# A change to a kernel

A Trainium2 kernel in raw Bass. Each change is traced through the code before it is run; then its result is given, and at the end why.

## The inputs

From the reference program:

~~~python
kernel_name = 'mk_gnn_resnorm_d4_gnn_r8_03eb74'
~~~

The reference program's inputs, by name, type and shape:

~~~text
x: float32 [1250, 1024]
src: int32 [21250]
dst: int32 [21250]
edge_type_8: int32 [21250]
L0_gnn_W: float32 [1024, 1024]
L0_gnn_b: float32 [1024]
L1_gnn_W_self0: float32 [1024, 1024]
L1_gnn_W_neigh0: float32 [1024, 1024]
L1_gnn_b0: float32 [1024]
L1_gnn_W_self1: float32 [1024, 1024]
L1_gnn_W_neigh1: float32 [1024, 1024]
L1_gnn_b1: float32 [1024]
L2_gnn_rms_w: float32 [1024]
L2_gnn_W_down: float32 [1024, 256]
L2_gnn_Wl: float32 [256, 256]
L2_gnn_Wr: float32 [256, 256]
L2_gnn_att: float32 [4, 64]
L2_gnn_W_up: float32 [256, 1024]
L3_gnn_weight: float32 [8, 1024, 1024]
L3_gnn_root: float32 [1024, 1024]
L3_gnn_bias: float32 [1024]
L3_gnn_w_gate: float32 [2048, 1024]
L3_gnn_b_gate: float32 [1024]
~~~

## The kernel

This version passes the check below. Parts that the changes do not touch are left out, as marked.

~~~python
from contextlib import ExitStack
import concourse.bass as bass
from concourse import mybir
F32 = mybir.dt.float32
F32R = mybir.dt.float32r
F16 = mybir.dt.float16
I32 = mybir.dt.int32
U16 = mybir.dt.uint16
ALU = mybir.AluOpType
ACT = mybir.ActivationFunctionType
AX = mybir.AxisListType
N = 1250
D = 1024
NT = 10
EP = 128
ET = 167
E_LAST = 41
NREL = 8
ROWS = [128] * 9 + [98]
CH = [(0, 418), (418, 416), (834, 416)]
TPAD = 1280
LN_EPS = 1e-5
RMS_EPS = 1e-6
NEG = -3.0e38
XS = 1024.0
WHOLE = 1.5 * 2.0 ** 23
KB = 1024
# ... lines 28 to 34 stand in the diff
YS = 56.0
BH = 2 * NBR
NS, NU = 16, 4
NSLAB = 12
X_LOADS = [("x", 7), *(("w", k) for k in range(8)), *(("x", p) for p in range(6, -1, -1))]
HS = 1024 * YS
NMX = 48
FOLD = [range(4 * n - 4, 4 * n) if 0 < n < 3 else range(8 + 104 * (n - 3) // 14, 8 + 104 * (n - 2) // 14) if 2 < n < 17 else range(0)
        for n in range(20)]
ONE_HOT = [range(0, E_LAST), range(E_LAST, 85), range(85, 129), range(129, ET)]
TALL = [NT] * BH
def behind(t):
    return min(max(int((t - 6) / (4.3 * NB)), 0), LAST_B)
SPLIT_SLAB = [behind(0 if q < NS else 52.5 * (q // 8 - 1) + 5.3 * (q % 8 // 2 + 1) + 3) for q in range(16 * NBR)]
COUNTED = [range(t, min(t + 14, ET)) for t in range(0, ET, 14)]
GROUPS, GT = 51, 4
TILES = GROUPS * GT
NPAD = TILES * 128
FAR = 1 << 20
SOON = 112
NGB, NUB, NYB, NOH, NZX, NLW = 6, 5, 3, 4, 3, 4
LATE_SET = (0, 0, 0, 0, 1, 0)
BESIDE_BUILD = {3: 0, 4: 1, 5: 2, 6: 3}
# ... lines 58 to 66 left out
class Signal:
    counted = False
    def __init__(self, h, step=1):
        self.h, self.step, self.n, self.at, self.total = h, step, 0, {}, 0
    def tick(self, *key):
        self.n += self.step
        self.at[key] = self.n
        return self.h, self.step
    def __call__(self, *key):
        return self.h, self.at[key] if Signal.counted else self.at.get(key, 0)
    def now(self):
        return self.h, self.n
class Banks:
# ... lines 80 to 90 left out
    def empty(self, *key):
        return self.out[self.former[key]] if Signal.counted else self.out[None]
    def at(self, *key):
        return self.tiles[self.of.get(key, 0)]
    def taken_out(self, signal, *key):
        h, step = signal.tick("bank", *key)
        self.out[key] = signal.now()
        return h, step
# ... lines 99 to 101 left out
    def wait_ge(self, h, v):
        if v > self.seen.get(h, 0):
            self.seen[h] = v
            self.e.wait_ge(h, v)
# ... lines 106 to 113 left out
def dedupe_groups(t0, n):
    return [list(range(g, min(g + 4, t0 + n))) for g in range(t0, t0 + n, 4)]
SPANS = [(0, 6), (6, 17), *((t0, min(t0 + 17, ET)) for t0 in range(17, ET, 17))]
SPAN_OF = [span for span in SPANS for t in range(*span)]
DUP0 = [[(ts, slice(t0, t1) if ts[-1] == t1 - 1 else None) for ts in dedupe_groups(t0, t1 - t0)] for t0, t1 in SPANS]
SPANS_FIRST = len(SPANS) - 3
def program(nc, x, xt, src, dst, ety, w0, b0, ws0, wn0, bb0, ws1, wn1, bb1, rmsw, wdown, wl, wr, att, wup, wupt,
            wslab, wroot, bias, wgx, wgu, bgate, out):
    ctx = ExitStack()
    with ctx:
        def at(name, shape, dt, kb):
            return nc.alloc_sbuf_tensor_at(name, shape, dt, offset=BASE + int(kb * KB))
        def dram(name, shape, dt=F32):
            return nc.dram_tensor(name, shape, dt, kind="Internal").ap()
        T0 = [dram(f"T0_{i}", (TPAD, N), U16) for i in range(3)]
# ... lines 129 to 135 left out
        EM = dram("EM", (TPAD, N * 4))
# ... lines 137 to 146 left out
        def steps(name):
            s = Signal(ctx.enter_context(nc.semaphore(name)))
            signals.append(s)
            return s
        def landed(name):
            s = Signal(ctx.enter_context(nc.semaphore(name)), 16)
            signals.append(s)
            return s
        P, V, A, G = steps("tensor_done"), steps("vector_done"), steps("scalar_done"), steps("gpsimd_done")
        edges, types, t0_fill0, b_in = landed("edges"), landed("types"), landed("t0_fill0"), landed("b_in")
        paced = [landed(f"paced{i}") for i in range(2)]
# ... lines 158 to 161 left out
        oh_in, rows_y = [landed(f"oh_in{i}") for i in range(NOH)], [landed(f"rows_y{i}") for i in range(NGB)]
        slab_in, bd_out = [landed(f"slab_in{i}") for i in range(NSLAB // 3)], landed("bd_out")
        x_in, x1_out = [landed(f"x_in{i}") for i in range(NX)], [landed(f"x1_out{i}") for i in range(NX)]
        w_in, t_out = [landed(f"w_in{i}") for i in range(2)], [landed(f"t_out{i}") for i in range(5)]
        t_in, h_in = [landed(f"t_in{i}") for i in range(5)], [landed(f"h_in{i}") for i in range(NL)]
        z_in, x2_out = [landed(f"z_in{i}") for i in range(NZ)], [landed(f"x2_out{i}") for i in range(NZ)]
        rf_in, vf_out = [landed(f"rf_in{i}") for i in range(6)], [landed(f"vf_out{i}") for i in range(3)]
        up_in = landed("up_in")
        ww_in = [[landed(f"ww_in{layer}{i}") for i in range(2)] for layer in range(2)]
        wd_in, wlr_in, xl_out, ed_out = landed("wd_in"), landed("wlr_in"), landed("xl_out"), landed("ed_out")
        slab_w, u_out = [landed(f"slab_w{i}") for i in range(6)], [landed(f"u_out{i}") for i in range(NU)]
        u_in, v_in = [landed(f"u_in{i}") for i in range(NUB)], [landed(f"v_in{i}") for i in range(2)]
        y_out, x3_out = [landed(f"y_out{i}") for i in range(NYB)], [landed(f"x3_out{i}") for i in range(2)]
        rows_in, em_put = [landed(f"rows_in{i}") for i in range(NG)], landed("em_put")
        dg_in = landed("dg_in")
        em_in = [landed(f"em_in{i}") for i in range(3)]
        wu_in, x2_in, bg_in = landed("wu_in"), landed("x2_in"), landed("bg_in")
        sx_in = landed("sx_in")
        late_in, zx_out = [landed(f"late_in{i}") for i in range(NLW)], [landed(f"zx_out{i}") for i in range(NZX)]
        xr_in = [landed(f"xr_in{i}") for i in range(3)]
        zx_in, out_put = [landed(f"zx_in{i}") for i in range(3)], [landed(f"out_put{i}") for i in range(3)]
        pairs = [ctx.enter_context(nc.psum_tensor(f"ps{i}", [128, 1024], F32)) for i in range(4)]
        psum = Banks([pairs[i // 2][:, 512 * (i % 2):512 * (i % 2) + 512] for i in range(8)], P.h)
# ... lines 185 to 191 stand in the diff
        times = at("times", [EP, ET], U16, 16.4375)
        adr = at("adr", [EP, 2, ET], I32, 10.375)
        cg = at("cg", [EP, ET], F32, 9)
        dg = at("dg", [128, NT], F32, 17.96875)
        ef = at("ef", [EP, 3, ET], F32, 11.75)
        key = at("key", [EP, 2, ET], F32, 13.75)
        dup = at("dup", [EP, 2, ET], F32, 15.125)
        tt = [at(f"tt{i}", [128, 256], F32, 11.75 + i) for i in range(5)]
        trash_i = at("trash_i", [128, 2], I32, 17.5)
        trash = at("trash", [128, 2], F32, 17.53125)
        onesf = at("onesf", [128, 2], F32, 17.59375)
        rw = at("rw", [128, 8], F32, 17.625)
        brel = at("brel", [128, 8], F32, 17.65625)
        bg = at("bg", [128, 8], F32, 17.6875)
        ident16 = at("ident16", [128, 128], F16, 17.71875)
        deg = at("deg", [128, 10], F32, 17.96875)
        dis = at("dis", [128, 10], F32, 18.03125)
        dinv = at("dinv", [128, 10], F32, 18.09375)
        rms = at("rms", [128, 10], F32, 18.15625)
        t10 = at("t10", [128, 10], F32, 18.21875)
        mvb = at("mvb", [128, NT, 2], F32, 18.28125)
        rsd = at("rsd", [128, NT], F32, 18.375)
# ... lines 214 to 231 left out
        slab = [at(f"slab{i}", [128, N], U16, O + 80 + 2.5 * i) for i in range(NSLAB)]
        step_i = at("step_i", [128, 64], I32, 1)
        step = at("step", [128, 64], F32, 1.25)
        own = at("own", [128, 4], F32, 2.84375)
# ... lines 236 to 257 left out
        dgp = at("dgp", [128, NT, 4], F32, O + 143.75)
# ... lines 259 to 335 left out
        which = [at(f"which{i}", [128, GT, 128], F16, 1 + i) for i in range(2)]
# ... lines 337 to 356 left out
        def tensor(pe):
# ... lines 358 to 367 left out
            def equal_keys(n, ts, room=5):
# ... lines 369 to 372 left out
                for m, t in enumerate(ts):
                    o = ps[0:EP, EP * m:EP * m + EP]
                    pe.matmul(o, ends16[:, 1, t:t + 1].broadcast_to([EP, EP]), nodes16[0:EP, 0:EP], start=True, stop=False)
                    i = pe.matmul(o, ends16[:, 0, t:t + 1].broadcast_to([EP, EP]), ident16[0:EP, 0:EP], start=False, stop=True)
                i.then_inc(*P.tick("eq", n, ts[0]))
            def degrees(c):
                if c == 0:
                    psum.take("degs", b=4)
                    w.wait_ge(*psum.empty("degs"))
                w.wait_ge(*V("oh", c))
                for m, t in enumerate(ONE_HOT[c]):
                    r = EP if c == 0 else EP - 1
                    i = pe.matmul(psum.at("degs")[0:32, 0:40], ohb[0:r, m, :], oha[0:r, m, :], start=(t == 0),
                                  stop=(t == ET - 1))
                i.then_inc(*P.tick("degs", c))
# ... lines 388 to 395 left out
            def project(n):
# ... lines 397 to 401 left out
                w.wait_ge(*paced[m % 2]("load", m))
                w.wait_ge(*paced[(m - 1) % 2]("load", m - 1))
# ... lines 404 to 411 left out
                        ps = psum.take("fold", g, m, b=5 + (2 * g + m) % 3)
                        w.wait_ge(*psum.empty("fold", g, m))
                    ps, t = psum.at("fold", g, m), sf[q % 6]
                    pe.matmul(ps[:, :], ups[:, 0, k, c], t[:, 0, :], start=(k == 0), stop=False)
                    pe.matmul(ps[:, :], ups[:, 0, k, c], t[:, 1, :], start=False, stop=False)
                    i = pe.matmul(ps[:, :], ups[:, 1, k, c], t[:, 0, :], start=False, stop=(k == 7))
                    if k == 7:
                        i.then_inc(*P.tick("fold", g, m))
                    elif m == 1:
                        i.then_inc(*P.tick("sf", q))
                if k == 7:
                    P.at["sf", q] = P.n
            for groups in DUP0[:SPANS_FIRST]:
                for ts, _ in groups:
                    equal_keys(0, ts)
            ps = psum.take("wmean", n=5)
            w.wait_ge(*up_in("up"))
            w.wait_ge(*psum.empty("wmean"))
            sum_of(ps[:, 0:256], [(onesf[:, 0:1].broadcast_to([128, 128]), upt[:, k, :]) for k in range(8)]).then_inc(*P.tick("wmean"))
            for n in range(20):
                project(n)
                if n < 3:
                    for ts, _ in DUP0[SPANS_FIRST + n]:
# ... lines 435 to 443 stand in the diff
                    pe.matmul(ps[:, 0:40], spread[:, :], dct[:, :], start=True, stop=True).then_inc(*P.tick("dega"))
                for q in FOLD[n]:
                    fold(q)
            def turn_rows(stage, i, tile):
                r = ROWS[i]
                for h in range(2):
                    ps = psum.take(stage, i, h)
                    w.wait_ge(*psum.empty(stage, i, h))
                    turn(ps, [(ps[:, 128 * m:128 * m + r], tile[0:r, 512 * h + 128 * m:512 * h + 128 * m + 128],
                               ident[0:r, 0:r]) for m in range(4)]).then_inc(*P.tick(stage, i, h))
            def first_layer(i, j, k):
                r = ROWS[i]
                ps = psum.at("z", i, j)
                for q, y in enumerate((yhi, ylo)):
                    ins = pe.matmul(ps[0:r, :], bp[0:ROWS[k], k, 128 * i:128 * i + r],
                                    y[0:ROWS[k], k, 512 * j:512 * j + 512], start=(k == 0 and q == 0),
                                    stop=(k == NT - 1 and q == 1))
                if k == NT - 1:
                    ins.then_inc(*P.tick("z", i, j))
            for i in range(4):
                for j in range(2):
                    psum.take("z", i, j)
            for k in range(NT):
# ... lines 467 to 478 left out
            def spread_weights(layer):
# ... lines 480 to 482 left out
                pe.matmul(ps[:, 0:2], wl_[0:2, layer, 2:3].broadcast_to([2, 128]), ident[0:2, 0:2], start=True, stop=True).then_inc(
# ... lines 484 to 519 left out
            for layer in range(2):
                for q in range(4):
# ... lines 522 to 540 left out
                    if layer == 0 and q == 1:
# ... lines 542 to 544 left out
                        pe.matmul(ps[:, 0:NBR], smx[0:NBR, NREL:].broadcast_to([NBR, 128]), ident[0:NBR, 0:NBR], start=True,
                                  stop=True).then_inc(*P.tick("bsc"))
                    if layer == 0 and q == 1:
# ... lines 548 to 551 left out
                        pe.matmul(ps[:, 16:16 + NT], onesf[:, 0:1].broadcast_to([128, 128]), rtot[:, :], start=True,
# ... lines 553 to 562 left out
                    if layer == 1 and q == 2:
# ... lines 564 to 566 left out
                        pe.matmul(ps[:, 0:1], wdm[0:1, 1:2].broadcast_to([1, 128]), ident[0:1, 0:1], start=True,
# ... lines 568 to 710 left out
            pe.matmul(ps[:, 0:3], smx[0:3, NREL:].broadcast_to([3, 128]), ident[0:3, 0:3], start=True,
# ... lines 712 to 768 left out
        def rsqrt(dve, w, y, v, t, *key):
            w.wait_ge(*A("sqrt", *key))
            dve.reciprocal(y, y).then_inc(*V.tick())
            w.wait_ge(*V.now())
            dve.tensor_tensor(t, v, y, ALU.mult).then_inc(*V.tick())
            w.wait_ge(*V.now())
            dve.tensor_tensor(t, t, y, ALU.mult).then_inc(*V.tick())
            w.wait_ge(*V.now())
            dve.tensor_scalar(out=t, in0=t, scalar1=-0.5, scalar2=1.5, op0=ALU.mult, op1=ALU.add).then_inc(*V.tick())
            w.wait_ge(*V.now())
            dve.tensor_tensor(y, y, t, ALU.mult).then_inc(*V.tick("rsqrt", *key))
        def rstd(dve, w, stage, i0, i1):
# ... lines 781 to 783 left out
            rsqrt(dve, w, rsd[:, i0:i1], vpe[:, i0:i1], nmr[:, i0:i1], stage, i0)
# ... lines 785 to 790 left out
        def vector(dve):
# ... lines 792 to 839 left out
            def low_fold(q):
# ... lines 841 to 843 left out
                dve.tensor_reduce(out=wmx[:, q:q + 1], in_=rf[q % 6][:, :], axis=AX.X, op=ALU.max,
# ... lines 845 to 867 left out
            def cell_hot(c):
                t0, n = COUNTED[c][0], len(COUNTED[c])
                if c == 0:
                    w.wait_ge(*t0_fill0("t0"))
                    w.wait_ge(*paced[0]("t0", 1))
                    w.wait_ge(*paced[1]("t0", 2))
# ... lines 874 to 877 left out
                for to, v, width in ((cell_a, key, 128), (cell_b, cnt, 80)):
                    dve.tensor_tensor(to[:, 0:n, :], v[:, 1, t0:t0 + n, None].broadcast_to([EP, n, width]),
                                      wide[:, None, 0:width].broadcast_to([EP, n, width]), ALU.is_equal).then_inc(
# ... lines 881 to 887 left out
            def sources():
                dve.tensor_reduce(out=own[:, :], in_=ident[:, :].rearrange("p (m b) -> p m b", m=4), axis=AX.X,
                                  op=ALU.add).then_inc(*V.tick())
                dve.tensor_copy(spread[:, :].rearrange("p (m b) -> p m b", m=4),
                                ident[0:32, None, 0:32].broadcast_to([32, 4, 32])).then_inc(*V.tick())
# ... lines 893 to 899 left out
                w.wait_ge(*V.now())
                dve.tensor_scalar(out=sab[:, 1, :], in0=sab[:, 1, :], scalar1=WHOLE, scalar2=None, op0=ALU.subtract).then_inc(
                    *V.tick())
                w.wait_ge(*V.now())
                dve.scalar_tensor_tensor(out=sab[:, 0, :], in0=sab[:, 1, :], scalar=-32.0, in1=sab[:, 0, :], op0=ALU.mult,
                                         op1=ALU.add).then_inc(*V.tick())
            def one_hot(c):
                t0, n = ONE_HOT[c][0], len(ONE_HOT[c])
                if c > 0:
                    w.wait_ge(*P("degs", c - 1))
                w.wait_ge(*V.now())
                for to, m, width in ((oha, 1, 40), (ohb, 0, 32)):
                    dve.tensor_tensor(to[:, 0:n, :], sab[:, m, t0:t0 + n, None].broadcast_to([EP, n, width]),
                                      step[:, None, 0:width].broadcast_to([EP, n, width]), ALU.is_equal).then_inc(
                        *V.tick("oh", c))
            def largest_piece(layer, j):
                w.wait_ge(*ww_in[layer][j % 2](j))
                dve.tensor_reduce(out=wm[layer][:, j:j + 1], in_=ww_[layer][j % 2][:, :, :], axis=AX.XY, op=ALU.max,
                                  apply_absolute_value=True).then_inc(*V.tick("wm", layer, j))
            def largest_of(layer):
                w.wait_ge(*V.now())
                dve.tensor_reduce(out=wl_[:, layer, 0:2], in_=wm[layer][:, :].rearrange("p (n j) -> p n j", n=2), axis=AX.X,
                                  op=ALU.max).then_inc(*V.tick("wl", layer))
# ... lines 923 to 929 stand in the diff
            w.wait_ge(*P("wmean"))
            dve.tensor_scalar(out=wmean[:, :], in0=psum.at("wmean")[:, 0:256], scalar1=1.0 / D, scalar2=None,
                              op0=ALU.mult).then_inc(*psum.taken_out(V, "wmean"))
            w.wait_ge(*V.now())
            dve.tensor_tensor(upt[:, :, :], upt[:, :, :], wmean[:, None, :].broadcast_to([128, 8, 256]),
                              ALU.subtract).then_inc(*V.tick("upt"))
            cells()
            def low_y(i):
                r = ROWS[i]
                for j in range(2):
                    c = slice(512 * j, 512 * j + 512)
                    w.wait_ge(*A("yhi", i, j))
                    dve.scalar_tensor_tensor(out=ylo[0:r, i, c], in0=yraw[0:r, i, c], scalar=dis[0:r, i:i + 1],
                                             in1=yhi[0:r, i, c].bitcast(F32), op0=ALU.mult,
                                             op1=ALU.subtract).then_inc(*V.tick("y", i, j))
            def add_slabs(k):
                r, s0, s1 = ROWS[k], slab[3 * k % NSLAB], slab[(3 * k + 1) % NSLAB]
                w.wait_ge(*slab_in[k % (NSLAB // 3)](k))
                dve.tensor_tensor(s0[0:r, :], s0[0:r, :], s1[0:r, :], ALU.add).then_inc(*V.tick("slab1", k))
            def whole_slab(k):
                r, s0, s2 = ROWS[k], slab[3 * k % NSLAB], slab[(3 * k + 2) % NSLAB]
                w.wait_ge(*V("slab1", k))
                if k == 1:
                    w.wait_ge(*P("fold", 2 * NFR - 1, 1))
                if k == 4:
                    for f in vf_out:
                        w.wait_ge(*f("last"))
                if k == 8:
                    w.wait_ge(*ct_out("ct"))
                dve.scalar_tensor_tensor(out=bp[0:r, k, :], in0=s0[0:r, :], scalar=1.0, in1=s2[0:r, :], op0=ALU.mult,
                                         op1=ALU.add, accum_out=dinv[0:r, k:k + 1]).then_inc(*V.tick("slab02", k))
                w.wait_ge(*V.now())
                blk = bp[0:r, k, 128 * k:128 * k + r]
                dve.tensor_tensor(blk, blk.bitcast(F32), ident[0:r, 0:r], ALU.add).then_inc(*V.tick("bp", k))
            for n in range(20):
                if n == 1:
                    w.wait_ge(*A("ups"))
                    dve.tensor_tensor(ups[:, 1, :, :], upt[:, :, :], ups[:, 0, :, :].bitcast(F32), ALU.subtract).then_inc(
                        *V.tick("ups"))
                for q in FOLD[n]:
                    low_fold(q)
                if n == 17:
                    w.wait_ge(*V.now())
                    dve.tensor_reduce(out=smx[:, 0:NBR], in_=wmx[:, :].rearrange("p (r q) -> p r q", r=NBR), axis=AX.X,
                                      op=ALU.max).then_inc(*V.tick("wmx"))
                    w.wait_ge(*V.now())
                    largest_of(0)
# ... lines 977 to 982 stand in the diff
                    for ts, columns in DUP0[SPANS_FIRST + n]:
                        equal_keys(0, ts, columns)
                if 2 <= n < 10:
                    for j in (2 * n - 4, 2 * n - 3):
                        largest_piece(0, j)
                if 2 <= n < 14:
                    cell_hot(n - 2)
                if n == 15:
# ... lines 991 to 1010 stand in the diff
                    add_slabs(k)
                    whole_slab(k)
                low_y(k)
            w.wait_ge(*V("bp", 9))
            dve.tensor_scalar(out=dinv[:, 0:9], in0=dinv[:, 0:9], scalar1=1.0, scalar2=None, op0=ALU.max).then_inc(*V.tick())
            dve.tensor_scalar(out=dinv[0:98, 9:10], in0=dinv[0:98, 9:10], scalar1=1.0, scalar2=None,
                              op0=ALU.max).then_inc(*V.tick())
            w.wait_ge(*V.now())
            dve.reciprocal(dinv[:, 0:9], dinv[:, 0:9]).then_inc(*V.tick())
            dve.reciprocal(dinv[0:98, 9:10], dinv[0:98, 9:10]).then_inc(*V.tick("dinv"))
            def turned_rows(stage, i):
                r = ROWS[i]
                for h in range(2):
                    pv = four(psum.at(stage, i, h), r)
                    s = (slice(None), slice(4 * h, 4 * h + 4), slice(128 * i, 128 * i + r))
                    w.wait_ge(*A(stage, i, h))
                    t = psum.taken_out(V, stage, i, h)
                    V.at[stage, i] = V.n
                    if stage in ("x2T", "x3T"):
                        to = (x16 if stage == "x2T" else x3t)
                        f, c = slice(4 * h, 4 * h + 4), slice(128 * i, 128 * i + r)
                        dve.scalar_tensor_tensor(out=to[:, f, 1, c], in0=pv, scalar=XS, in1=to[:, f, 0, c], op0=ALU.mult,
# ... lines 1033 to 1036 left out
            def largest_over_rows(layer):
                w.wait_ge(*P("wl", layer))
                dve.tensor_reduce(out=wl_[0:2, layer, 2:3], in_=psum.at("wl", layer)[0:2, 0:128], axis=AX.X, op=ALU.max).then_inc(
# ... lines 1040 to 1073 left out
            for i in range(NT):
                r, a = ROWS[i], i % NX
                w.wait_ge(*x_in[a](i))
                for j in range(2):
                    c = slice(512 * j, 512 * j + 512)
                    w.wait_ge(*P("z", i, j))
                    dve.scalar_tensor_tensor(out=zt[a][0:r, c], in0=psum.at("z", i, j)[0:r, :], scalar=dis[0:r, i:i + 1],
# ... lines 1081 to 1140 left out
            def edge_places(q, i):
# ... lines 1142 to 1160 left out
                elif (q, i) == (0, 3):
                    dve.tensor_tensor(member[:, :, :], e_bkt[:, None, :].broadcast_to([EP, NT, ET]),
                                      step[:, 0:NT, None].broadcast_to([EP, NT, ET]), ALU.is_equal).then_inc(*V.tick())
# ... lines 1164 to 1197 left out
                elif (q, i) == (1, 1):
                    w.wait_ge(*V.now())
                    dve.tensor_tensor(rank[:, :, :], rank[:, :, :], offs[:, :, None].broadcast_to([EP, NT, ET]), ALU.add).then_inc(
# ... lines 1201 to 1204 left out
                elif (q, i) == (1, 3):
                    w.wait_ge(*V.now())
                    dve.tensor_reduce(out=e_pos[:, :], in_=rank[:, :, :].rearrange("p i t -> p t i"), axis=AX.X, op=ALU.add).then_inc(
# ... lines 1208 to 1217 left out
                elif (q, i) == (1, 5):
                    dve.tensor_tensor(past[:, :, :], step[0:1, 0:GROUPS, None].broadcast_to([1, GROUPS, NT]),
                                      gend[0:1, None, :].broadcast_to([1, GROUPS, NT]), ALU.is_ge).then_inc(*V.tick())
                    w.wait_ge(*V.now())
                    dve.tensor_reduce(out=tile_f[:, :], in_=past[:, :, :], axis=AX.X, op=ALU.add).then_inc(*V.tick())
# ... lines 1223 to 1260 left out
            for layer in range(2):
# ... lines 1262 to 1266 left out
                for q in range(4):
# ... lines 1268 to 1284 left out
                    if layer == 0 and q == 0:
                        w.wait_ge(*P("bmx"))
                        dve.tensor_reduce(out=smx[0:NBR, NREL:], in_=psum.at("bmx")[0:NBR, 0:128], axis=AX.X, op=ALU.max).then_inc(
# ... lines 1288 to 1302 left out
                    for i in range(NT):
                        if layer == 0:
# ... lines 1305 to 1310 left out
                            if (q, i) == (1, 9):
                                w.wait_ge(*b_in("bb0"))
                                dve.tensor_reduce(out=wl_[:, 0, 3:4], in_=bc[:, :], axis=AX.X, op=ALU.max,
                                                  apply_absolute_value=True).then_inc(*V.tick())
                        else:
                            finish_outer(q, i)
                            if (q, i) == (0, 0):
                                w.wait_ge(*wd_in("wd"))
                                dve.tensor_tensor(wd[:, :, :], wd[:, :, :], rw[:, :, None].broadcast_to([128, 8, 256]),
                                                  ALU.mult).then_inc(*V.tick())
                            if (q, i) == (0, 2):
                                w.wait_ge(*V.now())
                                dve.tensor_reduce(out=wdm[:, 0:1], in_=wd[:, :, :], axis=AX.XY, op=ALU.max,
                                                  apply_absolute_value=True).then_inc(*V.tick("wdm"))
                            if (q, i) == (1, 0):
                                w.wait_ge(*P("wdm"))
                                dve.tensor_reduce(out=wdm[0:1, 1:2], in_=psum.at("wdm")[0:1, 0:128], axis=AX.X, op=ALU.max).then_inc(
# ... lines 1328 to 1348 left out
            dve.tensor_tensor(t10[:, :], rsd[:, :], rsd[:, :], ALU.mult).then_inc(*V.tick())
            w.wait_ge(*V.now())
            dve.tensor_tensor(t10[:, :], t10[:, :], mvb[:, :, 1], ALU.mult).then_inc(*V.tick())
            w.wait_ge(*V.now())
            dve.tensor_scalar(out=vpe[:, :], in0=t10[:, :], scalar1=RMS_EPS, scalar2=None, op0=ALU.add).then_inc(*V.tick("rmsv"))
            w.wait_ge(*V.now())
            w.wait_ge(*em_fill("em"))
            for i in range(NT):
                turned_rows("x2T", i)
                if i == 5:
                    rsqrt(dve, w, rms[:, :], vpe[:, :], t10[:, :], "rms")
# ... lines 1360 to 1388 left out
            for i0, i1 in ((0, 5), (5, 9), (9, 10)):
# ... lines 1390 to 1399 left out
                dve.tensor_tensor(zz_, zz_, atb[0:r, None, :].broadcast_to([r, m, 256]), ALU.mult).then_inc(*V.tick())
                w.wait_ge(*V.now())
                dve.tensor_reduce(out=ed[0:r, i0:i1, :].rearrange("p m h -> p (m h)"),
                                  in_=zz_.rearrange("p m (h d) -> p (m h) d", h=4), axis=AX.X, op=ALU.add).then_inc(*V.tick())
# ... lines 1404 to 1408 left out
                dve.tensor_tensor(ed[0:r, i0:i1, :], ed[0:r, i0:i1, :], dg[0:r, i0:i1, None].broadcast_to([r, m, 4]),
# ... lines 1410 to 1418 left out
            dve.tensor_reduce(out=yscale[:, 0:1], in_=sbw[:, 1, :], axis=AX.X, op=ALU.max).then_inc(*V.tick())
            def largest(j):
                w.wait_ge(*sx_in(j))
                dve.tensor_reduce(out=wmx2[:, j:j + 1], in_=sx[:, :], axis=AX.X, op=ALU.max,
# ... lines 1423 to 1426 left out
            for b, t0 in enumerate(range(0, ET, NB)):
                a, m = b % NG, min(NB, ET - t0)
                left, right, to = gl[a], gr[a], ee[:, t0:t0 + m, :].rearrange("p m h -> p (m h)")
# ... lines 1430 to 1440 left out
                dve.tensor_reduce(out=to, in_=left[:, 0:m, :].rearrange("p m (h d) -> p (m h) d", h=4), axis=AX.X,
# ... lines 1442 to 1444 left out
                dve.tensor_tensor(ee[:, t0:t0 + m, :], ee[:, t0:t0 + m, :], cg[:, t0:t0 + m, None].broadcast_to([EP, m, 4]),
# ... lines 1446 to 1452 left out
            dve.tensor_reduce(out=smx[:, 0:3], in_=wmx2[:, :].rearrange("p (r q) -> p r q", q=16), axis=AX.X,
                              op=ALU.max).then_inc(*V.tick("smx"))
            V.at["s8",] = V.n
            def maxima0(h):
                r = ROWS[0]
                w.wait_ge(*em_in[0](0))
                dve.tensor_reduce(out=mx[0:r, 0, h:h + 1], in_=eb[0][0:r, :, h], axis=AX.X, op=ALU.max,
                                  negate=True).then_inc(*V.tick("mx", 0, h))
            def maxima(i, part):
# ... lines 1462 to 1470 left out
                else:
# ... lines 1472 to 1478 left out
                    dve.tensor_reduce(out=mx[0:r, a, :], in_=m3[0:r, :, :].rearrange("p s h -> p h s"), axis=AX.X, op=ALU.max,
                                      negate=True).then_inc(*t)
            def normalise(i):
# ... lines 1482 to 1490 left out
                dve.tensor_tensor(gn[0:r, i, :].rearrange("p (h d) -> p h d", h=4), pv[:, :, 0:64],
                                  rd[0:r, a, :, None].broadcast_to([r, 4, 64]), ALU.mult).then_inc(*t)
# ... lines 1493 to 1551 left out
            dve.tensor_reduce(out=smx[0:3, NREL:], in_=psum.at("smx")[0:3, 0:128], axis=AX.X, op=ALU.max).then_inc(
# ... lines 1553 to 1681 left out
        def scalar(act):
# ... lines 1683 to 1705 left out
            act.dma_start(ei[EP - 1:EP, 1, 0:E_LAST], dst[whole:whole + E_LAST].rearrange("(p t) -> p t", p=1)).then_inc(
                *edges.tick())
            act.dma_start(ei[0:EP - 1, 2, :], ety[0:whole].rearrange("(p t) -> p t", t=ET)).then_inc(*types.tick())
            act.dma_start(ei[EP - 1:EP, 2, 0:E_LAST], ety[whole:whole + E_LAST].rearrange("(p t) -> p t", p=1)).then_inc(
                *types.tick("types"))
            w.wait_ge(*paced[0]("t0", 1))
            act.dma_start(upt[:, :, :], wupt).then_inc(*up_in.tick("up"))
            for q in range(5):
                load_fold(q)
            w.wait_ge(*V("upt"))
            copy(ups[:, 0, :, :], upt[:, :, :], "ups")
            for q in range(16 * NFR):
                if q >= 6:
                    w.wait_ge(*P("sf", q - 6))
                w.wait_ge(*rf_in[q % 6](q))
                copy(sf[q % 6][:, 0, :], rf[q % 6][:, :], "rf", q)
                if q + 5 < 16 * NFR:
                    load_fold(q + 5)
                if q % 8 == 3 and q > 8:
                    put_fold(q // 8 - 1)
            put_fold(2 * NFR - 1)
            for f in vf_out:
# ... lines 1728 to 1733 stand in the diff
                    c = slice(512 * j, 512 * j + 512)
                    act.mul(yhi[0:r, i, c], yraw[0:r, i, c], dis[0:r, i:i + 1]).then_inc(*A.tick("yhi", i, j))
            def turned_rows(stage, i, split):
                r = ROWS[i]
                for h in range(2):
                    pv = four(psum.at(stage, i, h), r)
                    s = (slice(None), slice(4 * h, 4 * h + 4), slice(128 * i, 128 * i + r))
                    w.wait_ge(*P(stage, i, h))
                    if stage in ("x2T", "x3T"):
                        to = (x16 if stage == "x2T" else x3t)
                        act.mul(to[:, 4 * h:4 * h + 4, 0, 128 * i:128 * i + r], pv, XS).then_inc(*A.tick(stage, i, h))
                    elif split:
                        if stage == "hT":
                            w.wait_ge(*V("ssc", 1))
                        act.mul(xh16[s], pv, XS if stage == "xT" else ssc[:, 1, 2:3]).then_inc(*A.tick(stage, i, h))
                    else:
                        act.activation(xT[s], pv, ACT.Copy).then_inc(*psum.taken_out(A, stage, i, h))
                A.at[stage, i] = A.n
            for i in range(NT):
                r, a = ROWS[i], i % NX
                root_of(rsd[:, i:i + 1], vpe[:, i:i + 1], V("vpe", "rs1", i), "rs1", i)
                w.wait_ge(*V("rs1", i))
                act.activation(zt[a][0:r, :], zt[a][0:r, :], ACT.Identity, scale=rsd[0:r, i:i + 1],
                               bias=nmr[0:r, i:i + 1]).then_inc(*A.tick("x1", i))
                w.wait_ge(*A("x1", i))
                act.dma_start(X1[128 * i:128 * i + r, :], zt[a][0:r, :]).then_inc(*x1_out[a].tick(i))
# ... lines 1760 to 1803 left out
            def finish_inner(q, i):
                r, n = ROWS[i], NT * q + i
                a = n % 5
                w.wait_ge(*psum.out["so", 0, q, i] if Signal.counted else V.now())
# ... lines 1808 to 1827 left out
            def finish_outer(q, i):
                r, a = ROWS[i], (NT * q + i) % 5
                if q < 3:
                    w.wait_ge(*psum.out["so", 1, q, i] if Signal.counted else V.now())
# ... lines 1832 to 1914 left out
            for i in range(NT):
                r = ROWS[i]
                w.wait_ge(*psum.out["xlr", i] if Signal.counted else V.now())
# ... lines 1918 to 1954 left out
            for g in range(BH):
                for m in range(NT):
# ... lines 1957 to 1960 left out
                    if (g, m) == (BH - 1, 4):
                        act.activation(t10[:, 0:1], onesf[:, 0:1], ACT.Exp).then_inc(*A.tick())
# ... lines 1963 to 2126 left out
        def gpsimd(pool):
            w = Waits(pool)
            pool.memset(ei[:, :, :], 0).then_inc(*G.tick("ei"))
            pool.memset(zero_w[:, :], 0.0).then_inc(*G.tick("zero_w"))
# ... lines 2131 to 2133 left out
            pool.affine_select(out=ident[:, :], in_=ident[:, :], compare_op=ALU.not_equal, fill=1.0, base=0,
                               pattern=[[-1, 128]], channel_multiplier=1).then_inc(*G.tick())
            w.wait_ge(*G("lmask"))
            pool.affine_select(out=lmask[:, :], in_=lmask[:, :], compare_op=ALU.is_gt, fill=0.0, base=0,
                               pattern=[[-1, 128]], channel_multiplier=1).then_inc(*G.tick())
            pool.iota(step_i[:, :], pattern=[[1, 64]], base=0, channel_multiplier=0).then_inc(*G.tick())
            pool.iota(wide_i[:, :], pattern=[[1, 128]], base=0, channel_multiplier=0).then_inc(*G.tick())
            pool.iota(trash_i[:, 0:1], pattern=[[0, 1]], base=N * N, channel_multiplier=1).then_inc(*G.tick())
            pool.iota(trash_i[:, 1:2], pattern=[[0, 1]], base=NREL * N * N, channel_multiplier=1).then_inc(*G.tick())
            pool.memset(onesf[:, :], 1.0).then_inc(*G.tick("const"))
            def past_the_last(n, fill, key):
                w.wait_ge(*V(key))
                pool.affine_select(out=ef[:, n, :], in_=ef[:, n, :], compare_op=ALU.is_gt, fill=float(fill),
                                   base=ET * (EP - 1) + E_LAST, pattern=[[-1, ET]], channel_multiplier=-ET).then_inc(
                    *G.tick(key))
            past_the_last(1, N, "ef")
            def add_counts(table, n, t, bound):
                flat = table.rearrange("a b -> (a b)").rearrange("(c d) -> c d", d=1)
                return pool.indirect_dma_start(
                    out=flat, out_offset=bass.IndirectOffsetOnAxis(ap=adr[:, n, t:t + 1], axis=0),
                    in_=times[:, t:t + 1], in_offset=None, bounds_check=bound, oob_is_err=True, compute_op=ALU.add)
            for t, n in enumerate(ORDER):
                if n == 0:
                    w.wait_ge(*t0_fill0("t0"))
                else:
                    w.wait_ge(*paced[n - 1]("t0", n))
# ... lines 2160 to 2166 stand in the diff
            def share(t):
                if t >= 2:
                    w.wait_ge(*ct_in[t % 2](t - 2))
                pool.indirect_dma_start(
                    out=cnt[:, 1, t:t + 1], out_offset=None, in_=CT.rearrange("a b -> (a b)").rearrange("(c d) -> c d", d=1),
                    in_offset=bass.IndirectOffsetOnAxis(ap=adr[:, 1, t:t + 1], axis=0)).then_inc(*ct_in[t % 2].tick(t))
            def put_record(t):
                if t >= 2:
                    w.wait_ge(*pt_put[t % 2](t - 2))
                to, of = (place[:, t:t + 1], rec_i[:, t, :]) if t < SOON else (rest_i[:, t - SOON, 4:5], rest_i[:, t - SOON, 0:4])
                pool.indirect_dma_start(
                    out=PT, out_offset=bass.IndirectOffsetOnAxis(ap=to, axis=0), in_=of,
                    in_offset=None, bounds_check=NPAD - 1, oob_is_err=True).then_inc(*pt_put[t % 2].tick(t))
            def multiplicity(t):
                w.wait_ge(*bd_out("bd"))
                if t >= 2:
                    w.wait_ge(*cg_in[t % 2](t - 2))
                pool.indirect_dma_start(
                    out=cg[:, t:t + 1], out_offset=None, in_=BD.rearrange("a b -> (a b)").rearrange("(c d) -> c d", d=1),
                    in_offset=bass.IndirectOffsetOnAxis(ap=adr[:, 0, t:t + 1], axis=0)).then_inc(*cg_in[t % 2].tick(t))
            w.wait_ge(*ct_out("ct"))
            w.wait_ge(*V("cells"))
            for t in range(ET):
# ... lines 2190 to 2200 left out
            def put_logits(t):
# ... lines 2202 to 2204 left out
                pool.indirect_dma_start(
                    out=diag, out_offset=bass.IndirectOffsetOnAxis(ap=adr[:, 0, t:t + 1], axis=0),
                    in_=ee[:, t, :], in_offset=None, bounds_check=TPAD * N - 1, oob_is_err=True).then_inc(*em_put.tick("last"))
            w.wait_ge(*xl_out("last"))
            for t in range(ET):
# ... lines 2210 to 2212 left out
                for to, table, row in ((gl, XL, 0), (gr, XR, 1)):
                    pool.indirect_dma_start(
                        out=to[a][:, m, :], out_offset=None, in_=table,
                        in_offset=bass.IndirectOffsetOnAxis(ap=ei[:, row, t:t + 1], axis=0)).then_inc(
# ... lines 2217 to 2261 left out
            for t in range(TILES):
# ... lines 2263 to 2265 left out
                pool.indirect_dma_start(
                    out=yg[a][:, :], out_offset=None, in_=YD, in_offset=bass.IndirectOffsetOnAxis(ap=recs_i[:, t, 0:1], axis=0),
                    bounds_check=NREL * N - 1, oob_is_err=False).then_inc(*rows_y[a].tick(t))
            for i in range(NT):
                r = ROWS[i]
                w.wait_ge(*zx_in[i % 3](i))
                w.wait_ge(*bg_in("bgate"))
                pool.tensor_tensor(zr[i % 3][0:r, :], zr[i % 3][0:r, :], bgr[0:r, :], ALU.add).then_inc(*G.tick("zx", i))
                w.wait_ge(*A("tanh", i))
                w.wait_ge(*xr_in[i % 3](i))
                pool.tensor_tensor(th[i % 2][0:r, :], th[i % 2][0:r, :], xr[i % 3][0:r, :], ALU.subtract).then_inc(*G.tick("th", i))
        def sync(sp):
            w = Waits(sp)
            def fill(table, value, r0, r1):
                u = value.shape[1]
                n = (r1 - r0) // 128 * (table.shape[1] // u)
                return sp.dma_start(table[r0:r1, :].rearrange("(p a) (b f) -> p (a b) f", p=128, f=u),
                                    value[:, None, :].broadcast_to([128, n, u]), allow_slow_non_contiguous=False)
            def bias_rows(v):
                return sp.dma_start(bc[:, :], v.rearrange("(a n) -> a n", a=1).broadcast_to([128, D]))
            w.wait_ge(*G("ei"))
            whole = ET * (EP - 1)
            sp.dma_start(ei[0:EP - 1, 0, :], src[0:whole].rearrange("(p t) -> p t", t=ET)).then_inc(*edges.tick())
# ... lines 2289 to 2298 stand in the diff
                w.wait_ge(*s.now())
                to, of = (wt[:, k, :], w0[:, k, :]) if a == "w" else (xin[:, N * k:N * k + N], xt[:, N * k:N * k + N])
                sp.dma_start(to, of).then_inc(*s.tick("load", m))
                if (a, k) == ("w", 7):
                    bias_rows(b0).then_inc(*b_in.tick("b0"))
            def load_piece_of(layer, j):
                if j < 16:
                    if j < 2 and layer == 0:
                        w.wait_ge(*V("ups"))
                    elif j < 2:
                        w.wait_ge(*P("am", 9, 2))
                    else:
                        w.wait_ge(*V("wm", layer, j - 2))
                    sp.dma_start(ww_[layer][j % 2][:, :, :], sage_weights[layer][j // 8][j % 8]).then_inc(
                        *ww_in[layer][j % 2].tick(j))
            for j in range(16):
                load_piece_of(0, j)
            w.wait_ge(*V("shares"))
            sp.dma_start(CT, shares[:, :]).then_inc(*ct_out.tick("ct"))
            def load_x(i):
                sp.dma_start(zt[i % NX][0:ROWS[i], :], x[128 * i:128 * i + ROWS[i], :]).then_inc(*x_in[i % NX].tick(i))
            def load_next_x(i):
# ... lines 2321 to 2323 left out
            for u in range(30):
# ... lines 2325 to 2330 left out
                sp.dma_start(slab[u % NSLAB][0:ROWS[k], :], T0[n][128 * k:128 * k + ROWS[k], :]).then_inc(*slab_in[k % (NSLAB // 3)].tick(k))
# ... lines 2332 to 2343 left out
            def load_loops():
                w.wait_ge(*V("rsqrt", "dis"))
# ... lines 2346 to 2425 left out
            w.wait_ge(*psum.out["so", 0, 3, 9] if Signal.counted else V.now())
# ... lines 2427 to 2444 left out
            sp.dma_start(atb[:, :], att.rearrange("h d -> (h d)").rearrange("(a n) -> a n", a=1).broadcast_to(
# ... lines 2446 to 2508 left out
            sp.dma_start(bgr[:, :], bgate.rearrange("(a n) -> a n", a=1).broadcast_to([128, D])).then_inc(*bg_in.tick("bgate"))
# ... lines 2510 to 2591 left out
        def count_steps():
            Signal.counted = False
# ... lines 2594 to 2597 left out
            Signal.counted = True
# ... lines 2599 to 2620 left out
def kernel(**inputs):
# ... lines 2622 to 2626 left out
    for name in _INS:
# ... lines 2628 to 2630 left out
        if name == "x_t":
            a = np.concatenate([a[:, :, i:i + 128].reshape(128, -1) for i in range(0, N, 128)][::-1], axis=1)
# ... lines 2633 to 2648 left out
~~~

## The check

Each version is built for the chip and then run in the instruction-level simulator with its race detector on. The run must end, and the outputs must be finite and agree with the reference within bounds. A version can fail by a data race, a semaphore race, a deadlock, NaN or inf, wrong values, a read of memory that it has not written, or a refusal by the build. The simulator fills memory that was never written with NaN and refuses most reads of bytes that still belong to an earlier tile. The race detector takes semaphore waits and drains, with what follows from them, as order. Queue order serves between TensorE's matmuls and transposes, except in the row-tile case below; on another engine it does not order a compute instruction's write after an earlier compute instruction's read, whatever the distance. It also counts as data races, when nothing orders them, two engines on one PSUM bank and 32-partition quadrant, reads included; two matmuls from different row tiles of one tiling mode into one bank and quadrant; and two Pool instructions in which different Q7 cores both read or both write the same 16 partitions, the cores being counted from each operand's start partition. A wait on an engine's compute instruction covers its earlier compute instructions. Most reads of SBUF or PSUM bytes last written under another tensor's name are refused, padding included.

## Change 1, to the kernel above

~~~diff
--- before.py
+++ after.py
@@ -28,7 +28,7 @@
 BASE = 16512
 NX, NL, NZ, NB, NPT, LAG = 4, 4, 10, 3, 11, 5
 NG, LAST_B = 3, (ET - 1) // NB
-ORDER = ([0, 1, 0, 1] + [2, 1, 0] * ET)[:ET]
+ORDER = ([0, 0, 1, 0, 1] + [2, 1, 0] * ET)[:ET]
 TURN_D = (8, 9, 2, 3, 4, 5, 6, 7, 0, 1)
 NBR = 7
 NFR = NBR
@@ -185,7 +185,7 @@
         ident = at("ident", [128, 128], F32, 0)
         lmask = at("lmask", [128, 128], F32, 0.5)
         zero_w = at("zero_w", [128, N], F32, 200.46875)
-        zero_c = zero_w[:, 0:N // 2].bitcast(U16)
+        zero_c = zero_w[:, :].bitcast(U16)
         bc = at("bc", [128, D], F32, 3)
         ei = at("ei", [EP, 3, ET], I32, 7)
         cnt = at("cnt", [EP, 2, ET], F32, 9)
@@ -435,9 +435,9 @@
                         equal_keys(0, ts)
                 if 3 <= n < 15:
                     counts(n - 3)
-                if 15 <= n < 19:
-                    degrees(n - 15)
-                if n == 19:
+                if 14 <= n < 18:
+                    degrees(n - 14)
+                if n == 18:
                     ps = psum.take("dega", b=4)
                     w.wait_ge(*V("dct"))
                     w.wait_ge(*psum.empty("dega"))
@@ -923,7 +923,7 @@
             for n, groups in enumerate(DUP0[:SPANS_FIRST]):
                 for ts, columns in groups:
                     equal_keys(0, ts, columns)
-                if n == 1:
+                if n == 3:
                     w.wait_ge(*types("types"))
                     dve.tensor_copy(ef[:, 2, :], ei[:, 2, :]).then_inc(*V.tick("types"))
             dve.memset(mvb[:, :, :], 1.0).then_inc(*V.tick())
@@ -977,6 +977,7 @@
                 if n == 18:
                     add_slabs(0)
                 if n == 19:
+                    rsqrt(dve, w, dis[:, :], deg[:, :], t10[:, :], "dis")
                     whole_slab(0)
                 project(n)
                 if n < 3:
@@ -991,20 +992,22 @@
                     one_over_counts()
                 if n == 10:
                     sources()
-                if 14 <= n < 18:
-                    one_hot(n - 14)
-                if n == 18:
+                if 13 <= n < 17:
+                    one_hot(n - 13)
+                if n == 17:
                     w.wait_ge(*P("degs", 3))
                     dve.tensor_copy(dct[:, :], psum.at("degs")[0:32, 0:40]).then_inc(*psum.taken_out(V, "degs"))
                     V.at["dct",] = V.n
-            w.wait_ge(*P("dega"))
-            dve.tensor_tensor(dgp[:, :, :], psum.at("dega")[:, 0:40].rearrange("p (i m) -> p i m", m=4),
-                              own[:, None, :].broadcast_to([128, NT, 4]), ALU.mult).then_inc(*psum.taken_out(V, "dega"))
-            w.wait_ge(*V.now())
-            dve.tensor_reduce(out=deg[:, :], in_=dgp[:, :, :], axis=AX.X, op=ALU.add).then_inc(*V.tick())
-            w.wait_ge(*V.now())
-            dve.tensor_scalar(out=deg[:, :], in0=deg[:, :], scalar1=1.0, scalar2=None, op0=ALU.add).then_inc(*V.tick("deg"))
-            rsqrt(dve, w, dis[:, :], deg[:, :], t10[:, :], "dis")
+                if n == 18:
+                    w.wait_ge(*P("dega"))
+                    dve.tensor_tensor(dgp[:, :, :], psum.at("dega")[:, 0:40].rearrange("p (i m) -> p i m", m=4),
+                                      own[:, None, :].broadcast_to([128, NT, 4]), ALU.mult).then_inc(
+                        *psum.taken_out(V, "dega"))
+                    w.wait_ge(*V.now())
+                    dve.tensor_reduce(out=deg[:, :], in_=dgp[:, :, :], axis=AX.X, op=ALU.add).then_inc(*V.tick())
+                    w.wait_ge(*V.now())
+                    dve.tensor_scalar(out=deg[:, :], in0=deg[:, :], scalar1=1.0, scalar2=None, op0=ALU.add).then_inc(
+                        *V.tick("deg"))
             w.wait_ge(*V("rsqrt", "dis"))
             for k in range(NT):
                 if k > 0:
@@ -1728,6 +1731,7 @@
                 f.at["last",] = f.n
             root_of(dis[:, :], deg[:, :], V("deg"), "dis")
             w.wait_ge(*V("rsqrt", "dis"))
+            w.wait_ge(*P("y", 19))
             for i in range(NT):
                 r = ROWS[i]
                 for j in range(2):
@@ -2160,7 +2164,7 @@
                 w.wait_ge(*t0_add[n].now())
                 w.wait_ge(*V("adr", 0, SPAN_OF[t][1] - 1))
                 add_counts(T0[n], 0, t, TPAD * N - 1).then_inc(*t0_add[n].tick(t))
-                if t == 3:
+                if t == 6:
                     past_the_last(2, NREL, "types")
             for s in t0_add:
                 s.at["last",] = s.n
@@ -2289,10 +2293,10 @@
             sp.dma_start(ei[EP - 1:EP, 0, 0:E_LAST], src[whole:whole + E_LAST].rearrange("(p t) -> p t", p=1)).then_inc(
                 *edges.tick())
             w.wait_ge(*G("zero_w"))
-            fill(T0[0], zero_c, 0, TPAD).then_inc(*t0_fill0.tick("t0"))
+            fill(T0[0].rearrange("(a t) b -> a (t b)", t=2), zero_c, 0, TPAD // 2).then_inc(*t0_fill0.tick("t0"))
             w.wait_ge(edges.h, edges.total)
-            fill(T0[1], zero_c, 0, TPAD).then_inc(*paced[0].tick("t0", 1))
-            fill(T0[2], zero_c, 0, TPAD).then_inc(*paced[1].tick("t0", 2))
+            fill(T0[1].rearrange("(a t) b -> a (t b)", t=2), zero_c, 0, TPAD // 2).then_inc(*paced[0].tick("t0", 1))
+            fill(T0[2].rearrange("(a t) b -> a (t b)", t=2), zero_c, 0, TPAD // 2).then_inc(*paced[1].tick("t0", 2))
             sp.dma_start(BD[N:N + 1, :], zero_w[0:1, :]).then_inc(*bd_out.tick())
             for m, (a, k) in enumerate(X_LOADS):
                 s = paced[m % 2]
~~~

### Trace

1. The diff, hunk by hunk.
 - `ORDER` gets one more leading 0. This touches which of `T0[0..2]` receives edge column t.
 - `zero_c` covers all of `zero_w`, so 2500 U16 instead of 1250.
 - Tensor: `degrees(0..3)` moves from n = 15..18 to n = 14..17, and the "dega" matmul from 19 to 18 (PSUM bank 4).
 - Vector: the "types" copy moves from span 1 to span 3 of `DUP0[:SPANS_FIRST]`.
 - Vector: `rsqrt(... "dis")` moves to n == 19, ahead of `whole_slab(0)` and `project(19)`.
 - Vector: `one_hot(0..3)` moves from n = 14..17 to 13..16, the "degs" copy from 18 to 17, and the "dega" block to n == 18.
 - Scalar: a wait on `P("y", 19)` is added before the `yhi` loop.
 - Pool: `past_the_last(2, NREL, "types")` moves from t == 3 to t == 6.
 - Sync: the three T0 fills use a view with two rows per line.

2. `ORDER`. Columns 0..4 go to tables 0, 0, 1, 0, 1, and then 2, 1, 0 repeats, cut to 167. Each add does `w.wait_ge(*t0_add[n].now())`, so two successive adds to T0[0] are ordered by the full completion count, which the Trainium skill requires for accumulating DMAs. Each table's fill is waited for by the `t0_fill0` or `paced[n - 1]` line. The three slabs are summed, so the distribution does not alter the total. Closed.

3. Fills. The view "(a t) b -> a (t b)" of [1280, 1250] is [640, 2500]. In `fill`, u = 2500 and n = 640 // 128 * (2500 // 2500) = 5. The destination is [128, 5, 2500] and the source is `value` broadcast to [128, 5, 2500]; 128 * 5 * 2500 = 1,600,000 = 1280 * 1250 elements. `zero_w` is [128, 1250] F32, or 5000 bytes, which is 2500 U16. `pool.memset(zero_w[:, :], 0.0)` writes all of it and `w.wait_ge(*G("zero_w"))` precedes the first fill. The shape closes. Any later tenant of those bytes is not printed.

4. Types. `SPANS` has 2 + 9 = 11 entries, so `SPANS_FIRST` = 8 and n = 3 exists. Does Pool at t = 6 wait on something that waits on Pool? Add 6 needs `V("adr", 0, 16)`, from span 1, and then `V("types")`, issued after span 3 (columns to 50). The printed part of these vector spans waits on nothing from the adds. No cycle is visible here.

5. Tensor and vector loops around bank 4. First, the waits as printed. In `degrees`, for c == 0: `psum.take("degs", b=4)` and `w.wait_ge(*psum.empty("degs"))`. `empty` returns `self.out[self.former[key]]`, the take-out of the bank's previous tenant. In `one_hot`, for c > 0: `w.wait_ge(*P("degs", c - 1))`.

6. Who is the previous tenant of bank 4? Folds use `b=5 + (2 * g + m) % 3`, banks 5, 6, 7. `equal_keys` has `room=5`, which fits rotation through banks 0..4, and runs until n = 2. `counts(0..11)` runs at n = 3..14 and accumulates over twelve trips, so it needs a bank held throughout. Its lines are left out. With folds on 5..7 and `project` rotating, a bank held from n = 3 and given at n = 15 to "degs" fits bank 4. That is an inference from the printed layout.

7. When is that tenant taken out? The last `cell_hot(11)` is vector n = 13, `counts(11)` is tensor n = 14, and the vector's consumer is `if n == 15:` `one_over_counts()`. The diff leaves this at n = 15. No other consumer of the finished counts is printed in that loop.

8. Old schedule by hand. Vector n = 14: `one_hot(0)`. Tensor n = 15: `degrees(0)` waits for `one_over_counts`. Vector n = 15: `one_over_counts()` comes first, then `one_hot(1)` waits for `P("degs", 0)`. The chain closes without a cycle.

9. New schedule. Vector n = 13: `one_hot(0)`. Tensor n = 14: `project(14)`, `counts(11)`, then `degrees(0)` waits for the take-out of the counts. Vector n = 14: `project(14)` passes, then `one_hot(1)` (n - 13 = 1) waits for `P("degs", 0)`. The vector cannot reach n = 15 and `one_over_counts()` until `degrees(0)` ends, and the tensor cannot start `degrees(0)` until `one_over_counts()` has read the bank. Each engine's queue is in order, so this is a cycle on every schedule, provided counts hold bank 4.

10. Does `one_hot(0)` at n = 13 overwrite something the counts still read? It now directly follows `cell_hot(11)`. Its old place at n = 14 had no printed wait on `counts(11)` either, and tensor issues `project(14)` before `counts(11)`. The placements are left out, so no overlap can be shown.

11. `rsqrt` at n = 19. It waits on `A("sqrt", "dis")`; scalar's `root_of` waits on `V("deg")`, ticked at the end of vector n = 18, and "dega" on tensor comes at n = 18 after `V("dct")`, ticked at vector n = 17. No cycle. `dis` is written before its readers.

12. Scalar's `yhi` loop. Before, `V("rsqrt", "dis")` came after vector `project(19)`, so it covered every vector write of `yraw`. Now `rsqrt` precedes `project(19)`. The added `w.wait_ge(*P("y", 19))` shows that the matmul finished, not that vector has evacuated it. The loop `act.mul(yhi[0:r, i, c], yraw[0:r, i, c], dis[0:r, i:i + 1])` has no other wait. If vector `project(19)` writes the last piece of `yraw`, as its position suggests, scalar reads that piece unordered: a data race. The body of vector `project` is left out.

13. Low-y and first layer. `low_y` waits on `A("yhi", i, j)` and comes after `project(19)` on vector itself. Nothing further is found there.

14. Weighing. Two faults are found. The cycle between `one_hot(1)` and `degrees(0)` stops vector and tensor at n = 14, on every schedule, and rests on the inferred bank of the counts. The unordered `yraw` read would come only after n = 19 and rests on the unseen body of `project`. If the first holds, the second is never reached. The forecast is a deadlock, with a data race as the second possibility.

Verdict before the run: it deadlocks (chance of passing: 10 in 100).

### Result

The version failed with a data race.

~~~text
RaceCondition: Single-core race (core 0)
READ(yraw_108) without proper synchronization with prior op WRITE(yraw_108) which is DVE instruction #559, but this READ is only synchronized with DVE instructions through #556.
Prior Instruction I-19930 : DVE TensorTensor wait:S[tensor_done]>=213 out=[dt.float32@yraw_108_set+9728:[[10240, 98], [1, 512]]] in=[dt.float32@ps0_set:[[1024, 98], [1, 512]], dt.float32@bc_52_set+512:[[1024, 98], [1, 512]]] op=AluOpType.add  update:S[vector_done]++1
Current Instruction I-26464 : ACT Activation out=[dt.float32r@yhi_157_set+9728:[[10240, 98], [1, 512]]] in=[dt.float32@yraw_108_set+9728:[[10240, 98], [1, 512]], 0, dt.float32@dis_75_set+9:[[10, 98], [1, 1]], 0] func=ActivationFunctionType.Identity  update:S[scalar_done]++1
~~~

## Trying a fix

Step 12: DVE #559 is `project(19)`'s write of rows 0 to 97, columns 512 to 1023, of the last `yraw` tile. The ACT read is ordered only through #556, since `rsqrt` moved ahead; `P("y", 19)` does not cover the write of vector `project(19)`, which comes after that matmul. Scalar needs vector's count after the loop.

~~~diff
--- before.py
+++ after.py
@@ -1009,4 +1009,5 @@
                     dve.tensor_scalar(out=deg[:, :], in0=deg[:, :], scalar1=1.0, scalar2=None, op0=ALU.add).then_inc(
                         *V.tick("deg"))
+            V.at["yraw", "all"] = V.n
             w.wait_ge(*V("rsqrt", "dis"))
             for k in range(NT):
@@ -1733,4 +1734,5 @@
             w.wait_ge(*V("rsqrt", "dis"))
             w.wait_ge(*P("y", 19))
+            w.wait_ge(*V("yraw", "all"))
             for i in range(NT):
                 r = ROWS[i]
~~~

The recorded count includes #559, so every `yhi` read follows every `yraw` write; `low_y` inherits that order through `A("yhi", i, j)`. No instruction or increment is added on vector, and nothing printed in `whole_slab(0)` or `project(19)` waits on the `yhi` loop. DVE #559 lies past n = 14, so the forecast deadlock did not occur. A fault in later left-out code, such as a new tenant meeting the wider fills, remains possible. Chance of passing: 86 in 100.

The patched version passed the check.

The run confirms that a vector count taken after the loop closes the race on the last `yraw` piece; it was not run on a chip. The patch cures the fault and keeps every line of the change. The nineteen earlier pieces now also wait for `whole_slab(0)` and `project(19)` on vector, more order than they need; a per-piece wait inside the `yhi` loop would keep that overlap.

## Why change 1 failed

The deciding rule, from the Trainium skill's architecture page, is that engines run independently and only semaphores order them. Before the change, the `rsqrt` of "dis" stood after the whole vector loop, so its count followed every vector write of `yraw`, and scalar's wait on it covered those writes too.

A chip has the same unordered read and could take stale `yraw`. The slow-Vector case that would show it was not run; Scalar's nineteen earlier pieces may often hide it.

The trace in hindsight. Step 12 reached the real fault, but step 14 ranked it below a cycle that does not exist. Steps 6 to 9 assumed that `counts` holds bank 4 until `one_over_counts()`; step 6 called this an inference, yet step 14 ranked the cycle first. The vector write in the message comes from trip n == 19, so the `one_hot(1)` of trip 14 had passed, and the patched version, with the same order, passes.

The printed `psum.take("degs", b=4)` does not name the former tenant, so it supported no cycle. For the race, the printed lines were firmer: the diff puts `rsqrt` before `project(n)`, the scalar wait names that `rsqrt`, and the new wait is on `P`. `low_y` and the `act.mul` line show `yraw` to be separate from the PSUM bank, so the matmul's count cannot cover the later copy from the bank into `yraw`. Step 12 left open that Vector writes it.

To carry over. When an instruction whose completion count others wait on is moved earlier on its engine, list the writes it used to follow and check that each reader of them is still ordered after them, by a wait on a count ticked after them or by what follows from another wait; a wait on the matmul does not cover the later copy out of PSUM.
